# A change to a kernel

A Trainium2 kernel in raw Bass. Each change is traced through the code before it is run; then its result is given, and at the end why.

## The inputs

From the reference program:

~~~python
kernel_name = 'mk_prb_d1_jaxref_r4_2d4126'
~~~

The reference program's inputs, by name, type and shape:

~~~text
L0_attn_x: float32 [8, 512, 256]
L0_attn_W_q: float32 [256, 256]
L0_attn_b_q: float32 [256]
L0_attn_W_k: float32 [256, 256]
L0_attn_b_k: float32 [256]
L0_attn_W_v: float32 [256, 256]
L0_attn_b_v: float32 [256]
L0_attn_W_o: float32 [256, 256]
L0_attn_b_o: float32 [256]
L0_attn_rel_k_table: float32 [5, 16]
L0_attn_rel_v_table: float32 [5, 16]
L0_ffn_W_r: float32 [256, 256]
L0_ffn_W_k: float32 [256, 256]
L0_ffn_W_v: float32 [256, 256]
L0_ffn_mu_r: float32 [256]
L0_ffn_mu_k: float32 [256]
~~~

## The kernel

This version passes the check below. Parts that the changes do not touch are left out, as marked.

~~~python
from contextlib import ExitStack
import numpy as np
import concourse.bass as bass
from concourse import mybir
F32 = mybir.dt.float32
F16 = mybir.dt.float16
F32R = mybir.dt.float32r
I32 = mybir.dt.int32
ALU = mybir.AluOpType
ACT = mybir.ActivationFunctionType
P = 128
HEADS, HD = 16, 16
CH = 2
GROUP = 4
STEPS = 8
SLOTS = 8
LEAD = 3
SCALE = 0.25
M_UNIT = 64.0
TWO_UNITS = float(np.full(2, M_UNIT, np.float16).view(np.float32)[0])
MASKED = -1e30
HIGH_BITS = -4096
EPS = 1e-5
ROOT_GUESS = 0x5F3759DF
NEWTON = 3
KEY_AT = [768, 0, 512, 384]
HEAD_COLS = 1280
FILLS = [
    [(0, 0, 0)],
    [(0, 1, 0), (0, 3, 384)],
    [(1, 0, 0)],
    [(1, 1, 0), (1, 3, 384)],
    [(0, 2, 0), (1, 2, 256)],
]
FILL_SLOT = {0: 0, 1: 1, 3: 2, 4: 3, 6: 4}
MAX_BANK = [n % 3 for n in range(STEPS * SLOTS - 1)] + [1]
JOBS = [
    ("xf", 0, 1, 0, 0, [0]),
    ("xf", 1, 1, 1, 1, [3]),
    ("heads", 2, -1, 0, 0, [4]),
    ("ffn_v", 1, 0, 0, 1, [5, 6, 7, 8]),
    ("q", 0, 1, 0, 0, [9, 9, 10, 10, 11, 11]),
    ("m", 1, 0, 0, 1, [11]),
    ("k", 0, 1, 0, 1, [13, 13, 14, 14, 15, 15]),
    ("q", 1, 1, 1, 0, [16, 16, 17, 17, 19, 19]),
    ("heads", 3, -1, 1, 1, [20]),
    ("k", 1, 1, 1, 0, [21, 21, 22, 22, 23, 23]),
    ("m", 2, 0, 1, 1, [25]),
    ("v", 0, 1, 0, 1, [28, 29, 30, 30]),
    ("pairs", 0, 1, 0, 0, [29]),
    ("band", 0, 1, 0, 0, [31]),
    ("yT", 0, -1, 0, 0, [33]),
    ("yT", 1, -1, 1, 1, [35]),
    ("heads", 0, 0, 2, 1, [37]),
    ("o", 0, -1, 0, 0, [37, 38, 39, 39]),
    ("o", 1, -1, 1, 1, [40, 41, 42, 43]),
    ("m", 3, 0, 2, 0, [41]),
    ("v", 1, 1, 1, 0, [43, 44, 45, 45]),
    ("ffn_k", 0, 1, 0, 1, [46, 46, 46, 47, 47, 47]),
# ... lines 60 to 66 left out
BANK_OF = {(what, which): bank for what, which, _, _, bank, _ in JOBS}
class Batch:
    def __init__(self, offset, register=None):
        self.offset, self.register = offset, register
    def __add__(self, n):
        return Batch(self.offset + n, self.register)
    def __sub__(self, n):
        return self + -n
    @property
    def parity(self):
        return self.offset % 2
    def real(self, batches):
        return self.register is not None or 0 <= self.offset < batches
    def is_first(self, offset):
        return self.register is None and self.offset == offset
    def index(self):
        return self.offset if self.register is None else self.register * 2 + self.offset
class Count:
    def __init__(self, sem, n, first, unit=1):
        self.sem, self.n, self.first, self.unit = sem, n, first, unit
    def after(self, it, pos):
        fixed = (self.n * (it.offset - self.first[0]) + pos - self.first[1] + 1) * self.unit
        if it.register is None:
            return self.sem, max(fixed, 0)
        assert fixed > 0, "an event before the first, in the loop"
        return self.sem, it.register * (2 * self.n * self.unit) + fixed
    def happened(self, it, pos):
        return it.register is not None or (it.offset, pos) >= self.first
def rwkv_attention_block(nc, x, W_q, b_q, W_k, b_k, W_v, b_v, W_o, b_o, rel_k, rel_v, W_r, W_fk, W_fv,
                         mu_r, mu_k, out):
    BATCHES, SEQ, E = x.shape
    TB = SEQ // P
    NG = HEADS // GROUP
# ... lines 100 to 102 left out
    with ExitStack() as ctx:
        def sb(name, shape, dt=F32):
            return ctx.enter_context(nc.sbuf_tensor(name, shape, dt))
        def sem(name):
            return ctx.enter_context(nc.semaphore(name))
# ... lines 108 to 119 left out
        key_mask = sb("key_mask", [P, SEQ])
        x_nat = [sb(f"x_nat{i}", [P, TB, E]) for i in range(2)]
        w_sum = [sb(f"w_sum{i}", [P, TB, E]) for i in range(2)]
        stats = sb("stats", [P, TB, 6])
        mean_var = sb("mean_var", [P, TB, 2])
        rstd, var_eps, root_a, root_b, neg_mean = (sb(n, [P, TB]) for n in ("rstd", "var_eps", "root_a", "root_b", "neg_mean"))
        turns = sb("turns", [P, TB * E])
        xn = turns[:, :].rearrange("p (t n) -> p t n", n=E)
        pair_rows = turns[:, 0:SEQ]
        yT = turns[:, :].rearrange("p (c n) -> p c n", n=SEQ)
        xf = sb("xf", [P, CH, SEQ + 1])
        dx = sb("dx", [P, CH, SEQ])
        xr = sb("xr", [P, CH, SEQ])
        xk = dx
        x_high, x_low = (sb(n, [P, CH, SEQ], F32R) for n in ("x_high", "x_low"))
        cut = sb("cut", [P, SEQ])
# ... lines 136 to 157 left out
        mT = sb("mT", [HEADS, P], F16)
        band_arg = [sb(f"band_arg{g}", [P, 2, GROUP, TB]) for g in range(NG)]
        band_exp = [sb(f"band_exp{g}", [P, 2, GROUP, TB]) for g in range(NG)]
        band_sum = sb("band_sum", [P, GROUP, TB])
        band_a = sb("band_a", [P, TB, GROUP, HD])
        band_b = sb("band_b", [P, TB, GROUP, HD])
        band_v = sb("band_v", [P, TB, GROUP, HD])
        oT = sb("oT", [P, SEQ])
        denom = sb("denom", [P, TB, GROUP])
        inv = sb("inv", [P, TB, GROUP])
        num = sb("num", [P, TB, GROUP, HD])
        y = sb("y", [P, TB, E])
        split_q = [nc.dram_tensor(f"split_q{c}", (2 * P, SEQ), F16, kind="Internal").ap() for c in range(CH)]
        split_k = [nc.dram_tensor(f"split_k{c}", (2 * P, SEQ), F16, kind="Internal").ap() for c in range(CH)]
        bank = [ctx.enter_context(nc.psum_tensor(f"bank{i}", [P, 512], F32)) for i in range(8)]
        max_bank, fill_bank, o_bank, spare = bank[0:3], bank[3:5], bank[5], bank[6:8]
        weights_in = [sem(f"w_{n}_in") for n in ("q", "k", "v", "o", "ffn")]
        rows_in = sem("rows_in")
        consts_ready, vconsts_ready, turned_weights, cols_made = (
            sem(n) for n in ("consts_ready", "vconsts_ready", "turned_weights", "cols_made"))
        weights_taken, cols_taken, rows_ready, zeros_ready, w_halved = (
            sem(n) for n in ("weights_taken", "cols_taken", "rows_ready", "zeros_ready", "w_halved"))
        pool_waited, dve_waited, sp_waited = sem("pool_waited"), sem("dve_waited"), sem("sp_waited")
        def count(name, n, first, unit=1):
            return Count(sem(name), n, first, unit)
        x_loaded = count("x_loaded", 1, (-2, 0), 16)
        ln_step = count("ln_step", 2, (-2, 0))
        centred = count("centred", TB, (-2, 0))
        root_step = count("root_step", 3 * NEWTON + 3, (-2, 0))
        xn_made = count("xn_made", 1, (-2, 0))
        xn_turned = count("xn_turned", 2, (-1, 0))
        xf_stored = count("xf_stored", 2, (-1, 0))
        q_made = count("q_made", 2, (-1, 0))
        q_taken = count("q_taken", 2, (-1, 0))
        q_low = count("q_low", 2, (-1, 0))
        k_made = count("k_made", 2, (-1, 0))
        k_high = count("k_high", 2, (-1, 0))
        k_low = count("k_low", 2, (-1, 0))
        k_taken = count("k_taken", 2, (-1, 0))
        split_stored = [count(f"split_stored{c}", 4, (-1, 0), 16) for c in range(CH)]
        stack_loaded = [count(f"stack_loaded{g}", 6, (0 if g == 3 else -1, 0), 16) for g in range(NG)]
        pairs_summed = count("pairs_summed", 1, (-1, 0))
        pairs_taken = count("pairs_taken", 1, (-1, 0))
        band_turned = count("band_turned", 1, (-1, 0))
        band_taken = count("band_taken", 1, (-1, 0))
        v_made = count("v_made", 2, (-1, 0))
        v_taken = count("v_taken", 2, (-1, 0))
        v_own_made = count("v_own_made", 2, (-1, 0))
        v_shifted = count("v_shifted", 3, (-1, 0), 16)
        dx_made = count("dx_made", 2, (-1, 0))
        x_halved = count("x_halved", 2, (-1, 0))
        x_high_made = count("x_high_made", 2, (-1, 0))
        xk_high_made = count("xk_high_made", 2, (-1, 0))
        x_rested = count("x_rested", 2, (-1, 0))
        xk_halved = count("xk_halved", 2, (-1, 0))
# ... lines 213 to 230 left out
        m_copied = count("m_copied", 4, (-1, 3))
        m_row = [count(f"m_row{g}", 1, (-1 if g == 0 else 0, 0), 16) for g in range(NG)]
        scored = count("scored", 40, (0, 0))
        probs_made = count("probs_made", 40, (0, 0))
# ... lines 235 to 250 left out
        def spare_free(job, it):
            n, at, bank = job - 1, it, JOBS[job][4]
            while True:
                if n < 0:
                    n, at = n + len(JOBS), at - 1
                what, _, ahead, pos, b, _ = JOBS[n]
                if b == bank and (at.offset < -1 or (at + ahead).real(BATCHES)):
                    return last_read[what].after(at, pos)
                n -= 1
        def iterations(eng, body):
            for b in (-2, -1, 0):
                body(Batch(b))
            with eng.Fori(0, 3) as i:
                body(Batch(1, i))
                body(Batch(2, i))
            for b in (7, 8):
                body(Batch(b))
        def has_ln(it):
            return it.register is not None or it.offset <= 6
        def max_target(it, s):
            return (it, s + LEAD) if s + LEAD < STEPS else (it + 1, s + LEAD - STEPS)
        def max_back(n):
            back = 1
            while MAX_BANK[n - back] != MAX_BANK[n]:
                back += 1
            return back
        SETTLE = {1: (0, 1), 3: (0, 2), 5: (0, 3), 7: (1, 0)}
        TAIL = {0: (-1, 2), 2: (-1, 3), 4: (0, 0), 6: (0, 1)}
        TAKE = (5, 21, 38, 51)
        BAND = {1: (-1, 3), 3: (0, 0), 5: (0, 1), 7: (0, 2)}
# ... lines 281 to 283 left out
        def _(sp):
            def load_weights():
                for n, (src, dst) in enumerate(((W_q, w_whole[0]), (W_k, w_whole[1]), (W_v, w_v), (W_o, w_o))):
                    sp.dma_start(dst[:, :, :], src.rearrange("(c p) n -> p c n", p=P)).then_inc(weights_in[n], 16)
                for n, src in enumerate((W_r, W_fk, W_fv)):
                    sp.dma_start(probs[0][:, n, 0:CH * E].rearrange("p (c n) -> p c n", c=CH),
                                 src.rearrange("(c p) n -> p c n", p=P)).then_inc(weights_in[4], 16)
# ... lines 291 to 306 left out
            def store_split(it, c):
                for n, (src, dst, half, ready) in enumerate((
                        (qh, split_q, 0, q_taken), (ql, split_q, 1, q_low),
                        (kh, split_k, 0, k_high), (kl, split_k, 1, k_low))):
                    if n == 0 and (it.register is not None or it.offset >= 0):
                        for g in (2 * c, 2 * c + 1):
                            sp.wait_ge(*stack_loaded[g].after(it if g == 3 else it - 1, 5))
                            sp.sem_inc(sp_waited, 1)
                    sp.wait_ge(*ready.after(it, c))
                    sp.dma_start(dst[c].rearrange("(h l e) t -> h l e t", l=2, e=HD)[:, half, :, :],
                                 src[:, c, :]).then_inc(split_stored[c].sem, 16)
            def body(it):
# ... lines 319 to 321 left out
                if has_ln(it):
                    if it.register is not None or it.offset > -2:
                        sp.wait_ge(*ln_step.after(late, 0))
                        sp.sem_inc(sp_waited, 1)
                    if it.register is not None or it.offset >= 0:
# ... lines 327 to 329 left out
                    sp.dma_start(x_nat[it.parity][:, :, :], x_rows[bass.ds(where, 1)].rearrange("o p t e -> p (o t) e")
                                 if it.register is not None else x_rows[where]).then_inc(x_loaded.sem, 16)
                if it.is_first(-2):
                    load_weights()
# ... lines 334 to 340 left out
                if late.real(BATCHES):
                    for j in range(2):
                        sp.wait_ge(*summed.after(it, j))
                        at = late.index()
                        dst = (out_rows[bass.ds(at, 1)].rearrange("o p t e -> p (o t) e")
                               if it.register is not None else out_rows[at])
                        sp.dma_start(dst[:, 2 * j:2 * j + 2, :], w_sum[late.parity][:, 2 * j:2 * j + 2, :]).then_inc(out_stored[j].sem, 16)
                if nxt.real(BATCHES):
                    sp.wait_ge(*v_taken.after(it, 1))
# ... lines 350 to 360 left out
        def _(pool):
# ... lines 362 to 386 left out
            def split_q_low(it, c):
                pool.wait_ge(*q_taken.after(it, c))
                pool.wait_ge(*split_stored[c].after(it - 1, 3))
                nc.gpsimd.tensor_tensor(ql[:, c, :], qf[:, c, :], qh[:, c, :], ALU.subtract).then_inc(q_low.sem, 1)
            def split_k_low(it, c):
                pool.wait_ge(*k_high.after(it, c))
                pool.wait_ge(*split_stored[c].after(it - 1, 3))
                nc.gpsimd.tensor_tensor(kl[:, c, :], kf[:, c, :], kh[:, c, :], ALU.subtract).then_inc(k_low.sem, 1)
            def body(it):
                nxt = it + 1
                for s in range(STEPS):
                    if s == 0 and nxt.real(BATCHES):
                        for c in range(CH):
                            pool.wait_ge(*x_high_made.after(it, c))
                            nc.gpsimd.tensor_tensor(x_low[:, c, :], xf[:, c, 1:SEQ + 1], x_high[:, c, :].bitcast(F32),
                                                    ALU.subtract).then_inc(x_rested.sem, 1)
                        for c in range(CH):
                            pool.wait_ge(*xf_stored.after(it, c))
                            if c == 0:
                                pool.wait_ge(*ffn_k_made.after(it - 1, 1))
                            nc.gpsimd.tensor_tensor(dx[:, c, :], xf[:, c, 0:SEQ], xf[:, c, 1:SEQ + 1],
                                                    ALU.subtract).then_inc(dx_made.sem, 1)
                    if s == 1 and it.real(BATCHES):
                        pool.wait_ge(*ffn_v_taken.after(it, 0))
# ... lines 411 to 440 left out
                    if s == 4 and nxt.real(BATCHES):
                        for c in range(CH):
                            pool.wait_ge(*xk_high_made.after(it, c))
                            nc.gpsimd.tensor_tensor(x_low[:, c, :], xk[:, c, :], x_high[:, c, :].bitcast(F32),
                                                    ALU.subtract).then_inc(xk_rested.sem, 1)
                    if s in BAND and (it + BAND[s][0]).real(BATCHES):
                        at, g = it + BAND[s][0], BAND[s][1]
# ... lines 448 to 460 left out
                        nc.gpsimd.tensor_tensor(band_a[:, :, :, :], own, e_own.unsqueeze(3).to_broadcast(wide),
                                                ALU.mult).then_inc(band_step.sem, 1)
                        nc.gpsimd.tensor_tensor(band_b[:, :, :, :], prev, e_prev.unsqueeze(3).to_broadcast(wide),
                                                ALU.mult).then_inc(band_step.sem, 1)
                        pool.wait_ge(*band_step.after(at, 3 * pos + 2))
                        nc.gpsimd.tensor_tensor(band_v[:, :, :, :], band_a[:, :, :, :], band_b[:, :, :, :],
# ... lines 467 to 482 left out
        def _(act):
# ... lines 484 to 491 left out
            def take_weights():
                for n, dst in enumerate((w_rT, w_whole[2], w_fvT)):
                    act.wait_ge(turned_weights, n + 1)
                    nc.scalar.activation(dst[:, :, :], bank[3 + n][:, :].rearrange("p (c n) -> p c n", c=CH),
                                         ACT.Copy, scale=0.5 if dst is w_fvT else 1.0).then_inc(weights_taken, 1)
            def take_cols():
                act.wait_ge(cols_made, 1)
                nc.scalar.activation(cols[:, :, :], o_bank[:, 0:12].rearrange("p (a c) -> p a c", c=CH),
                                     ACT.Copy).then_inc(cols_taken, 1)
                act.wait_ge(cols_taken, 1)
            def take_gate(it, j):
                act.wait_ge(*gate_made.after(it, j))
                act.wait_ge(*ffn_added.after(it if j else it - 1, 1 - j))
                nc.scalar.activation(gate[:, 2 * j:2 * j + 2, :],
                                     spare[BANK_OF["gate", j]][:, :].rearrange("p (t n) -> p t n", t=2),
                                     ACT.Tanh, scale=0.5).then_inc(gate_taken.sem, 1)
            def body(it):
                nxt, late = it + 1, it - 1
                for s in range(STEPS):
                    for k in range(SLOTS):
                        n = SLOTS * s + k
                        if k == 0 and s in TAIL and (it + TAIL[s][0]).real(BATCHES):
# ... lines 514 to 516 left out
                            nc.scalar.activation(oT[:, :], o_bank[:, :], ACT.Copy).then_inc(o_taken.sem, 1)
                        if n == 5 and it.is_first(-1):
                            take_cols()
                        if n == 8 and it.is_first(-1):
                            take_weights()
                        if n in (1, 4) and nxt.real(BATCHES):
# ... lines 523 to 528 left out
                        if n in (3, 6, 35, 37) and nxt.real(BATCHES):
                            c = int(n in (6, 37))
                            halved, done = (x_halved, x_high_made) if n < 8 else (xk_halved, xk_high_made)
                            act.wait_ge(*halved.after(it, c))
                            act.wait_ge(*(ffn_k_made.after(late, 1) if n < 8 else k_made.after(it, 1)))
                            nc.scalar.activation(x_high[:, c, :], cut[:, :],
                                                 ACT.Copy).then_inc(done.sem, 1)
                        if s in SETTLE and n == {1: 12, 3: 26, 5: 42, 7: 59}[s] and (it + SETTLE[s][0]).real(BATCHES):
                            at, g = it + SETTLE[s][0], SETTLE[s][1]
                            act.wait_ge(*m_turned.after(at, g - 1))
                            before = (at, g - 1) if g else (at - 1, 3)
                            act.wait_ge(*m_row[before[1]].after(before[0] - (before[1] == 0), 0))
                            nc.scalar.activation(mT[:, :], spare[BANK_OF["m", g]][0:HEADS, 0:P // 2].bitcast(F16),
# ... lines 542 to 566 left out
                            nc.scalar.activation(pair_rows[:, :], spare[BANK_OF["pairs", 0]][:, :],
                                                 ACT.Copy).then_inc(pairs_taken.sem, 1)
                        if n == 32 and nxt.real(BATCHES):
                            act.wait_ge(*band_turned.after(it, 0))
                            nc.scalar.activation(band[nxt.parity][:, :, :, :].rearrange("p t a (c h) -> p (t a c) h", h=8),
                                                 spare[BANK_OF["band", 0]][:, :].rearrange("p (g w) -> p g w", w=32)[:, :, 0:8],
                                                 ACT.Copy).then_inc(band_taken.sem, 1)
                        if s in SETTLE and (it + SETTLE[s][0]).real(BATCHES):
                            at, g = it + SETTLE[s][0], SETTLE[s][1]
                            if k == 3:
                                act.wait_ge(*band_shifted.after(at, g - 1))
                                act.wait_ge(*band_values.after(at - 1, g + 1))
                                nc.scalar.activation(band_exp[g][:, :, :, :], band_arg[g][:, :, :, :], ACT.Exp,
                                                     scale=SCALE).then_inc(band_exped.sem, 1)
                        if n in (34, 36) and late.real(BATCHES):
                            c = (n - 34) // 2
                            act.wait_ge(*y_turned.after(it, c))
                            if nxt.real(BATCHES):
                                act.wait_ge(*band_taken.after(it, 0))
                            nc.scalar.activation(yT[:, c, :], spare[BANK_OF["yT", c]][:, :],
                                                 ACT.Copy).then_inc(yT_stored.sem, 1)
                        if n in (48, 54) and nxt.real(BATCHES):
                            c = (n - 48) // 6
                            act.wait_ge(*ffn_k_made.after(it, c))
                            act.wait_ge(*ffn_k_taken.after(late, c))
                            nc.scalar.activation(ffn_act[:, c, :], spare[BANK_OF["ffn_k", c]][:, :],
                                                 ACT.Relu).then_inc(relu_made.sem, 1)
                        if n in range(44, 49) and has_ln(it):
                            if n < 44 + TB:
                                t = n - 44
                                if t == 0:
                                    act.wait_ge(*ln_step.after(it, 1))
                                    if nxt.real(BATCHES):
                                        act.wait_ge(*band_turned.after(it, 0))
                                    if late.real(BATCHES):
                                        act.wait_ge(*o_made.after(it, 1))
                                nc.scalar.activation(xn[:, t, :], x_nat[it.parity][:, t, :], ACT.Identity,
                                                     bias=neg_mean[:, t:t + 1]).then_inc(centred.sem, 1)
                            if n > 44:
                                t = n - 45
                                act.wait_ge(*centred.after(it, t))
                                last = nc.scalar.activation(xn[:, t, :], xn[:, t, :], ACT.Copy, scale=rstd[:, t:t + 1])
                                if t == TB - 1:
                                    last.then_inc(xn_made.sem, 1)
                        if n == 57 and nxt.real(BATCHES):
                            take_gate(it, 0)
                        if k in FILL_SLOT and it.real(BATCHES):
                            f, g, i0 = FILL_SLOT[k], s // 2, 2 * (s % 2)
                            b, parts = (5 * s + f) % 2, FILLS[f]
                            act.wait_ge(*scored.after(it, 5 * s + f))
                            if f == 0 and s % 2 == 0:
                                act.wait_ge(*o_added.after(it, g - 1))
                            if f == 4:
                                dst = probs[g % 2][:, i0:i0 + 2, KEY_AT[2]:KEY_AT[2] + 256]
                                src = fill_bank[b][:, :].rearrange("p (h w) -> p h w", h=2)
                            else:
                                h, j, _ = parts[0]
                                dst = probs[g % 2][:, i0 + h, KEY_AT[j]:KEY_AT[j] + 512]
                                src = fill_bank[b][:, :]
                            nc.scalar.activation(dst, src, ACT.Exp, scale=SCALE).then_inc(probs_made.sem, 1)
                if nxt.real(BATCHES):
                    take_gate(it, 1)
            iterations(act, body)
        @block.vector
        def _(dve):
            def make_rows():
                dve.wait_ge(rows_in, 8 * 16)
                per_head = "p (h d) -> p h d"
                first_rel = rel_row[:, 0, :].unsqueeze(1).to_broadcast([1, HEADS, HD])
                nc.vector.tensor_tensor(rows[0:1, 1, :].rearrange(per_head, d=HD),
                                        b_k_row[:, :].rearrange(per_head, d=HD), first_rel, ALU.add)
                for n, r in ((2, 2), (3, 1)):
                    nc.vector.tensor_tensor(rows[0:1, n, :].rearrange(per_head, d=HD),
                                            rel_row[:, r, :].unsqueeze(1).to_broadcast([1, HEADS, HD]), first_rel,
                                            ALU.subtract)
                nc.vector.tensor_scalar(rows[0:1, 4:6, :], mu_rows[:, :, :], -1.0, 1.0, ALU.mult,
                                        ALU.add).then_inc(rows_ready, 1)
            def add_value_biases():
                per_head = "p (h d) -> p h d"
                for r in range(3):
                    wide = lambda n: rel_v_all[:, n, :].unsqueeze(1).to_broadcast([P, HEADS, HD])
                    first = wide(2) if r == 2 else b_v_all[:, :].rearrange(per_head, d=HD)
                    nc.vector.tensor_tensor(v_bias[:, r, :].rearrange(per_head, d=HD), first, wide(r % 2),
                                            ALU.subtract if r == 2 else ALU.add).then_inc(vconsts_ready, 1)
            def halve_weights(n):
                whole, high, low = w_whole[n], w_high[n], w_low[n]
                if n > 0:
                    dve.wait_ge(*x_high_made.after(Batch(-1), 1))
                part = cut[:, :].rearrange("p (c n) -> p c n", c=CH)
                nc.vector.tensor_scalar(part.bitcast(I32), whole[:, :, :].bitcast(I32), HIGH_BITS, None,
                                        ALU.bitwise_and).then_inc(w_halved, 1)
                dve.wait_ge(w_halved, 3 * n + 1)
                nc.vector.tensor_copy(high[:, :, :], part).then_inc(w_halved, 1)
                dve.wait_ge(w_halved, 3 * n + 2)
                nc.vector.tensor_tensor(low[:, :, :], whole[:, :, :], high[:, :, :].bitcast(F32),
                                        ALU.subtract).then_inc(w_halved, 1)
            def halve_x(it, c, src, made, done):
                dve.wait_ge(*(x_high_made if made is xf_stored else xk_high_made).after(it, c - 1))
                if made is xf_stored:
                    dve.wait_ge(*xf_stored.after(it, c))
                else:
                    dve.wait_ge(*mixed.after(it, 2 + c))
                nc.vector.tensor_scalar(cut[:, :].bitcast(I32), src.bitcast(I32), HIGH_BITS, None,
                                        ALU.bitwise_and).then_inc(done.sem, 1)
            def finish_setup():
                dve.wait_ge(vconsts_ready, 3)
                dve.wait_ge(consts_ready, 15)
                dve.wait_ge(cols_taken, 1)
            def take_heads(it, s):
                at, g = it + TAIL[s][0], TAIL[s][1]
                src = spare[BANK_OF["heads", g]][:, :].rearrange("p (t h d) -> p t h d", t=TB, h=GROUP)
                dve.wait_ge(*heads_turned.after(at, g + 2))
                dve.wait_ge(*band_values.after(at, g + 1))
                dve.wait_ge(*y_made.after(at, g + 1))
                nc.vector.tensor_tensor(denom[:, :, :], src[:, :, :, HD],
                                        band_sum[:, :, :].rearrange("p h t -> p t h"),
                                        ALU.add).then_inc(head_step.sem, 1)
                nc.vector.tensor_tensor(num[:, :, :, :], src[:, :, :, 0:HD], band_v[:, :, :, :],
                                        ALU.add).then_inc(heads_taken.sem, 1)
            def invert(it, s):
                at, g = it + TAIL[s][0], TAIL[s][1]
                dve.wait_ge(*head_step.after(at, 2 * g + 4))
                nc.vector.reciprocal(inv[:, :, :], denom[:, :, :]).then_inc(head_step.sem, 1)
            def normalise(it, s):
                at, g = it + TAIL[s][0], TAIL[s][1]
                dve.wait_ge(*heads_taken.after(at, g + 2))
                dve.wait_ge(*head_step.after(at, 2 * g + 5))
                nc.vector.tensor_tensor(y[:, :, GROUP * g * HD:GROUP * (g + 1) * HD].rearrange("p t (h d) -> p t h d", d=HD),
                                        num[:, :, :, :], inv[:, :, :].unsqueeze(3).to_broadcast([P, TB, GROUP, HD]),
                                        ALU.mult).then_inc(y_made.sem, 1)
            def root_step_at(it, n):
                bits = mybir.dt.int32
                dve.wait_ge(*(root_step.after(it, n - 1) if n else ln_aggr.after(it, 0)))
                if n == 0:
                    nc.vector.tensor_scalar(neg_mean[:, :], mean_var[:, :, 0], -1.0, None, ALU.mult)
                    made = nc.vector.tensor_scalar(var_eps[:, :], mean_var[:, :, 1], EPS, None, ALU.add)
                elif n == 1:
                    made = nc.vector.tensor_scalar(root_a[:, :].bitcast(bits), var_eps[:, :].bitcast(bits), 1, None,
                                                   ALU.logical_shift_right)
                elif n == 2:
                    made = nc.vector.tensor_scalar(rstd[:, :].bitcast(bits), root_a[:, :].bitcast(bits), -1,
                                                   ROOT_GUESS, ALU.mult, ALU.add)
                elif n % 3 == 0:
                    made = nc.vector.scalar_tensor_tensor(root_a[:, :], rstd[:, :], -0.5, rstd[:, :], ALU.mult, ALU.mult)
                elif n % 3 == 1:
                    made = nc.vector.tensor_tensor(root_b[:, :], root_a[:, :], var_eps[:, :], ALU.mult)
                else:
                    made = nc.vector.scalar_tensor_tensor(rstd[:, :], root_b[:, :], 1.5, rstd[:, :], ALU.add, ALU.mult)
                made.then_inc(root_step.sem, 1)
                if n == 3 * NEWTON + 2:
                    dve.wait_ge(*root_step.after(it, n))
                    dve.sem_inc(ln_step.sem, 1)
            def settle_max(it, s):
                at, g = it + SETTLE[s][0], SETTLE[s][1]
                apart = beside[:, :, GROUP * g:GROUP * (g + 1)].rearrange("p t h -> p h t")
                dve.wait_ge(*max_taken.after(at, 8 * (2 * g + 1 - LEAD) + 7))
                if g == 0:
                    dve.wait_ge(*beside_made.after(at - 1, 2))
                nc.vector.scalar_tensor_tensor(m16[g][:, :, :], mx[g][:, :, :], -1.0 / M_UNIT, apart,
                                               ALU.mult, ALU.min).then_inc(m_rounded.sem, 1)
            def prepare_band(it, n):
                scores = band[(it + 1).parity]
                if n == 0:
                    dve.wait_ge(*band_taken.after(it, 0))
                    made = nc.vector.memset(scores[0:1, 0, 1, :], MASKED)
                elif n == 1:
                    dve.wait_ge(*beside_made.after(it, 0))
                    made = nc.vector.tensor_tensor(beside[:, :, :], scores[:, :, 0, :], scores[:, :, 1, :], ALU.max)
                else:
                    dve.wait_ge(*beside_made.after(it, 1))
                    made = nc.vector.tensor_scalar(beside[:, :, :], beside[:, :, :], -1.0 / M_UNIT, None, ALU.mult)
                made.then_inc(beside_made.sem, 1)
            def shift_band(it, s):
                at, g = it + SETTLE[s][0], SETTLE[s][1]
                pair = band[at.parity][:, :, :, GROUP * g:GROUP * (g + 1)]
                dve.wait_ge(*m_rounded.after(at, g - 1))
                dve.wait_ge(*band_exped.after(at - 1, g - 1))
                for n in range(2):
                    last = nc.vector.scalar_tensor_tensor(band_arg[g][:, n], m16[g][:, :, :], M_UNIT,
                                                          pair[:, :, n, :].rearrange("p t h -> p h t"),
                                                          ALU.mult, ALU.add)
                last.then_inc(band_shifted.sem, 1)
            def body(it):
                nxt, late = it + 1, it - 1
                for s in range(STEPS):
                    for k in range(SLOTS):
                        n = SLOTS * s + k
                        if it.is_first(-1):
                            if n == 0:
                                make_rows()
# ... lines 757 to 774 left out
                        if n in (9, 62) and (it + n // 62).real(BATCHES):
                            at, j, pos = (it, 1, 0) if n == 9 else (nxt, 0, 1)
                            dve.wait_ge(*ffn_v_made.after(it, pos))
                            dve.wait_ge(*gate_taken.after(at - 1, j))
                            half = gate[:, 2 * j:2 * j + 2, :]
                            nc.vector.scalar_tensor_tensor(half, half, 1.0,
                                                           spare[BANK_OF["ffn_v", j]][:, :].rearrange("p (t n) -> p t n", t=2),
                                                           ALU.add, ALU.mult).then_inc(ffn_v_taken.sem, 1)
                        if n in (18, 19, 26, 27) and nxt.real(BATCHES):
                            c, part = (n - 18) // 8, (n - 18) % 8
                            if part == 0:
                                dve.wait_ge(*k_high.after(it, c))
                                dve.wait_ge(*q_taken.after(it, c))
                                dve.wait_ge(*pairs_summed.after(late, 0))
                                dve.wait_ge(*v_shifted.after(late, 2))
                                nc.vector.scalar_tensor_tensor(band_prod[:, 0, c, :], kf[:, c, :], cols[:, 2, c:c + 1],
                                                               qf[:, c, :], ALU.add, ALU.mult)
                            else:
                                nc.vector.scalar_tensor_tensor(band_prod[:, 1, c, 1:SEQ], kf[:, c, 0:SEQ - 1],
                                                               cols[:, 3, c:c + 1], qf[:, c, 1:SEQ],
                                                               ALU.add, ALU.mult).then_inc(k_taken.sem, 1)
                        if n in (2, 5) and nxt.real(BATCHES):
                            c = n // 5
                            halve_x(it, c, xf[:, c, 1:SEQ + 1], xf_stored, x_halved)
                        if n in (34, 35) and nxt.real(BATCHES):
                            c = n - 34
                            halve_x(it, c, xk[:, c, :], None, xk_halved)
                        if n in (13, 15, 28, 30) and nxt.real(BATCHES):
                            c = (13, 15, 28, 30).index(n) % 2
                            dst, row = (xr, 4) if n < 28 else (xk, 5)
                            dve.wait_ge(*dx_made.after(it, c))
                            if n >= 28:
                                dve.wait_ge(*mixed.after(it, c))
                            nc.vector.scalar_tensor_tensor(dst[:, c, :], dx[:, c, :], cols[:, row, c:c + 1],
                                                           xf[:, c, 1:SEQ + 1], ALU.mult,
                                                           ALU.add).then_inc(mixed.sem, 1)
                        if n in (31, 32, 46, 47) and nxt.real(BATCHES):
                            j, r = (n - 31) // 15, (n - 31) % 15
                            src = spare[BANK_OF["v", j]][:, :].rearrange("p (t h d) -> p t h d", t=2, h=HEADS)
                            if r == 0:
                                dve.wait_ge(*v_made.after(it, j))
                            if n == 31:
                                dve.wait_ge(*pairs_summed.after(it, 0))
                            ts = slice(2 * j, 2 * j + 2)
                            dst = (v0[nxt.parity][:, ts, :, 0:HD],
                                   v_next[:, ts, :].rearrange("p t (h d) -> p t h d", d=HD))[r]
                            bias = v_bias[:, r, :].rearrange("p (h d) -> p h d", d=HD).unsqueeze(1)
                            last = nc.vector.tensor_tensor(dst, src, bias.to_broadcast([P, 2, HEADS, HD]), ALU.add)
                            if r == 1:
                                last.then_inc(v_taken.sem, 1)
                        if n in (40, 44) and late.real(BATCHES):
                            j = (n - 40) // 4
                            dve.wait_ge(*o_made.after(it, j))
                            dve.wait_ge(*ffn_added.after(late, 0))
                            w = w_sum[late.parity][:, 2 * j:2 * j + 2, :]
                            nc.vector.tensor_tensor(w, w,
                                                    spare[BANK_OF["o", j]][:, :].rearrange("p (t n) -> p t n", t=2),
                                                    ALU.add).then_inc(summed.sem, 1)
                        if n in (49, 55) and nxt.real(BATCHES):
                            c = (n - 49) // 6
                            dve.wait_ge(*relu_made.after(it, c))
                            nc.vector.scalar_tensor_tensor(ffn_act[:, c, :], spare[BANK_OF["ffn_k", c]][:, :], 0.0,
                                                           ffn_act[:, c, :], ALU.max, ALU.mult).then_inc(ffn_k_taken.sem, 1)
                        if n in (10, 11, 12, 14) and has_ln(it):
                            t = (10, 11, 12, 14).index(n)
                            if t == 0:
                                dve.wait_ge(*x_loaded.after(it, 0))
                            last = nc.vector.bn_stats(stats[:, t, :], x_nat[it.parity][:, t, :])
                            if t == TB - 1:
                                last.then_inc(ln_step.sem, 1)
                        if n == 17 and has_ln(it):
                            dve.wait_ge(*xn_made.after(late, 0))
                            dve.wait_ge(*ln_step.after(it, 0))
                            dve.sem_inc(dve_waited, 1)
                            for t in range(TB):
                                last = nc.vector.bn_aggr(mean_var[:, t, :], stats[:, t, :])
                            last.then_inc(ln_aggr.sem, 1)
                        if n in range(30, 30 + 3 * NEWTON + 3) and has_ln(it):
                            root_step_at(it, n - 30)
                        if n in (51, 52, 53) and nxt.real(BATCHES):
                            prepare_band(it, n - 51)
                        at, pair = max_target(it, s)
                        if at.real(BATCHES):
                            g, i, qb = pair // 2, 2 * (pair % 2) + k // 4, TB - 1 - k % 4
                            width = P * (qb + 1)
                            dve.wait_ge(*max_scored.after(it, 8 * s + k))
                            dve.sem_inc(dve_waited, 1)
                            nc.vector.tensor_tensor_reduce(out=max_bank[MAX_BANK[n]][:, 0:width], in0=max_bank[MAX_BANK[n]][:, 0:width],
                                                           in1=key_mask[:, SEQ - width:SEQ], scale=1.0,
                                                           scalar=MASKED, op0=ALU.add, op1=ALU.max,
                                                           accum_out=mx[g][:, i, qb:qb + 1]).then_inc(max_taken.sem, 1)
            ln_aggr = count("ln_aggr", 1, (-2, 0))
            iterations(dve, body)
        @block.tensor
        def _(pe):
            def turn_weights():
                pe.wait_ge(weights_in[4], 3 * 16)
                pe.wait_ge(cols_taken, 1)
                for n in range(3):
                    for ci in range(CH):
                        for di in range(CH):
                            at = E * di + P * ci
                            last = nc.tensor.transpose(bank[3 + n][:, E * ci + P * di:E * ci + P * (di + 1)],
                                                       probs[0][:, n, at:at + P], ident[:, :])
                    last.then_inc(turned_weights, 1)
            def turn_rows():
                pe.wait_ge(rows_ready, 1)
                for r in range(6):
                    for c in range(CH):
                        last = nc.tensor.matmul(o_bank[:, CH * r + c:CH * r + c + 1], rows[0:1, r, P * c:P * (c + 1)],
                                                one[:, :], start=True, stop=True)
                last.then_inc(cols_made, 1)
# ... lines 887 to 906 left out
            def spare_work(it, job, n):
                what, which, ahead, pos, b, parts = JOBS[job]
                of, late, dst = it + ahead, it - 1, spare[b]
                token_blocks = dict(v=(w_v, xf, 1, v_made), o=(w_o, yT, 0, o_made), gate=(w_rT, xr, 0, gate_made),
                                    ffn_v=(w_fvT, ffn_act, 0, ffn_v_made))
                channel_blocks = dict(q=(0, q_made), k=(1, k_made), ffn_k=(2, ffn_k_made))
                if n == 0:
                    pe.wait_ge(*spare_free(job, it))
                if what in token_blocks:
                    if n == 0:
                        if what == "o":
                            pe.wait_ge(*yT_stored.after(it, 1))
                        if what == "ffn_v":
                            pe.wait_ge(*ffn_k_taken.after(it if which == 0 else late, 1))
                        if what == "gate":
                            pe.wait_ge(*mixed.after(it, 1))
# ... lines 923 to 926 left out
                    at = first + P * (2 * which + t)
                    last = nc.tensor.matmul(dst[:, E * t:E * (t + 1)], src[:, ci, at:at + P], weights[:, ci, :],
                                            start=(ci == 0), stop=(ci == CH - 1))
                    if n == 3:
                        last.then_inc(done.sem, 1)
                elif what in channel_blocks:
                    if n == 0:
                        pe.wait_ge(*(xk_rested if what == "ffn_k" else x_rested).after(it, 1))
                    w, done = channel_blocks[what]
                    ci, pair = n // 3, n % 3
                    weights = (w_high, w_high, w_low)[pair][w]
                    src = (x_high, x_low, x_high)[pair]
                    last = nc.tensor.matmul(dst[:, :], weights[:, ci, P * which:P * (which + 1)],
                                            src[:, ci, :], start=(n == 0), stop=(n == 3 * CH - 1))
                    if n == 3 * CH - 1:
# ... lines 942 to 952 left out
                elif what == "xf":
                    pe.wait_ge(*xn_made.after(late, 0))
                    for t in range(TB):
                        last = nc.tensor.transpose(dst[:, P * t:P * (t + 1)], xn[:, t, P * which:P * (which + 1)], ident[:, :])
# ... lines 957 to 975 left out
            def body(it):
                for s in range(STEPS):
                    for k in range(SLOTS):
# ... lines 979 to 981 left out
                        if at.real(BATCHES):
                            g, i, qb = pair // 2, 2 * (pair % 2) + k // 4, TB - 1 - k % 4
                            if pair % 2 == 0 and k == 0:
                                pe.wait_ge(*stack_loaded[g].after(at if g == 3 else at - 1, 5))
                            pe.wait_ge(*max_taken.after(it, 8 * s + k - max_back(8 * s + k)))
                            nc.tensor.matmul(max_bank[MAX_BANK[8 * s + k]][:, 0:P * (qb + 1)], q_stack[g][:, i, P * qb:P * (qb + 1)],
                                             k_stack[g][:, i, 0:P * (qb + 1)], start=True,
                                             stop=True).then_inc(max_scored.sem, 1)
                        if k in FILL_SLOT and it.real(BATCHES):
                            f, g, i0 = FILL_SLOT[k], s // 2, 2 * (s % 2)
                            b, parts = (5 * s + f) % 2, FILLS[f]
                            if f == 0 and s % 2 == 0:
                                pe.wait_ge(*m_row[g].after(it - 1 if g == 0 else it, 0))
                            pe.wait_ge(*probs_made.after(it, 5 * s + f - 2))
                            for h, j, col in parts:
# ... lines 997 to 1023 left out
_INS = ["L0_attn_x", "L0_attn_W_q", "L0_attn_b_q", "L0_attn_W_k", "L0_attn_b_k", "L0_attn_W_v", "L0_attn_b_v",
        "L0_attn_W_o", "L0_attn_b_o", "L0_attn_rel_k_table", "L0_attn_rel_v_table", "L0_ffn_W_r", "L0_ffn_W_k",
        "L0_ffn_W_v", "L0_ffn_mu_r", "L0_ffn_mu_k"]
def kernel(**inputs):
# ... lines 1028 to 1033 left out
    for name in _INS:
        a = _np.ascontiguousarray(inputs[name])
        arrays[f"in_{name}_dram"] = a
        args.append(nc.dram_tensor(f"in_{name}_dram", a.shape, _mybir.dt.from_np(a.dtype), kind="ExternalInput").ap())
    shape = inputs["L0_attn_x"].shape
    args.append(nc.dram_tensor("out_0_dram", shape, _mybir.dt.float32, kind="ExternalOutput").ap())
# ... lines 1040 to 1043 left out
~~~

## The check

Each version is built for the chip and then run in the instruction-level simulator with its race detector on. The run must end, and the outputs must be finite and agree with the reference within bounds. A version can fail by a data race, a semaphore race, a deadlock, NaN or inf, wrong values, a read of memory that it has not written, or a refusal by the build. The simulator fills memory that was never written with NaN and refuses most reads of bytes that still belong to an earlier tile. The race detector takes semaphore waits and drains, with what follows from them, as order. Queue order serves between TensorE's matmuls and transposes, except in the row-tile case below; on another engine it does not order a compute instruction's write after an earlier compute instruction's read, whatever the distance. It also counts as data races, when nothing orders them, two engines on one PSUM bank and 32-partition quadrant, reads included; two matmuls from different row tiles of one tiling mode into one bank and quadrant; and two Pool instructions in which different Q7 cores both read or both write the same 16 partitions, the cores being counted from each operand's start partition. A wait on an engine's compute instruction covers its earlier compute instructions. Most reads of SBUF or PSUM bytes last written under another tensor's name are refused, padding included.

## Change 1, to the kernel above

~~~diff
--- before.py
+++ after.py
@@ -27,9 +27,9 @@
 HEAD_COLS = 1280
 FILLS = [
     [(0, 0, 0)],
-    [(0, 1, 0), (0, 3, 384)],
+    [(0, 3, 384), (0, 1, 0)],
     [(1, 0, 0)],
-    [(1, 1, 0), (1, 3, 384)],
+    [(1, 3, 384), (1, 1, 0)],
     [(0, 2, 0), (1, 2, 256)],
 ]
 FILL_SLOT = {0: 0, 1: 1, 3: 2, 4: 3, 6: 4}
@@ -591,7 +591,7 @@
                             act.wait_ge(*ffn_k_taken.after(late, c))
                             nc.scalar.activation(ffn_act[:, c, :], spare[BANK_OF["ffn_k", c]][:, :],
                                                  ACT.Relu).then_inc(relu_made.sem, 1)
-                        if n in range(44, 49) and has_ln(it):
+                        if n in range(44, 49) and has_ln(it) and not it.is_first(-2):
                             if n < 44 + TB:
                                 t = n - 44
                                 if t == 0:
@@ -620,7 +620,7 @@
                                 dst = probs[g % 2][:, i0:i0 + 2, KEY_AT[2]:KEY_AT[2] + 256]
                                 src = fill_bank[b][:, :].rearrange("p (h w) -> p h w", h=2)
                             else:
-                                h, j, _ = parts[0]
+                                h, j, _ = parts[-1]
                                 dst = probs[g % 2][:, i0 + h, KEY_AT[j]:KEY_AT[j] + 512]
                                 src = fill_bank[b][:, :]
                             nc.scalar.activation(dst, src, ACT.Exp, scale=SCALE).then_inc(probs_made.sem, 1)
@@ -799,11 +799,12 @@
                         if n in (34, 35) and nxt.real(BATCHES):
                             c = n - 34
                             halve_x(it, c, xk[:, c, :], None, xk_halved)
-                        if n in (13, 15, 28, 30) and nxt.real(BATCHES):
-                            c = (13, 15, 28, 30).index(n) % 2
-                            dst, row = (xr, 4) if n < 28 else (xk, 5)
+                        mix_slots = (13, 15, 16, 17) if it.is_first(-1) else (13, 15, 28, 30)
+                        if n in mix_slots and nxt.real(BATCHES):
+                            c = mix_slots.index(n) % 2
+                            dst, row = (xr, 4) if n < mix_slots[2] else (xk, 5)
                             dve.wait_ge(*dx_made.after(it, c))
-                            if n >= 28:
+                            if n >= mix_slots[2]:
                                 dve.wait_ge(*mixed.after(it, c))
                             nc.vector.scalar_tensor_tensor(dst[:, c, :], dx[:, c, :], cols[:, row, c:c + 1],
                                                            xf[:, c, 1:SEQ + 1], ALU.mult,
@@ -830,6 +831,12 @@
                             nc.vector.tensor_tensor(w, w,
                                                     spare[BANK_OF["o", j]][:, :].rearrange("p (t n) -> p t n", t=2),
                                                     ALU.add).then_inc(summed.sem, 1)
+                        if n == 44 and it.is_first(-2):
+                            dve.wait_ge(*ln_step.after(it, 1))
+                            for t in range(TB):
+                                last = nc.vector.tensor_scalar(xn[:, t, :], x_nat[0][:, t, :], mean_var[:, t, 0:1],
+                                                               rstd[:, t:t + 1], ALU.subtract, ALU.mult)
+                            last.then_inc(xn_made.sem, 1)
                         if n in (49, 55) and nxt.real(BATCHES):
                             c = (n - 49) // 6
                             dve.wait_ge(*relu_made.after(it, c))
@@ -849,8 +856,9 @@
                             for t in range(TB):
                                 last = nc.vector.bn_aggr(mean_var[:, t, :], stats[:, t, :])
                             last.then_inc(ln_aggr.sem, 1)
-                        if n in range(30, 30 + 3 * NEWTON + 3) and has_ln(it):
-                            root_step_at(it, n - 30)
+                        root_slot = 18 if it.is_first(-1) else 30
+                        if n in range(root_slot, root_slot + 3 * NEWTON + 3) and has_ln(it):
+                            root_step_at(it, n - root_slot)
                         if n in (51, 52, 53) and nxt.real(BATCHES):
                             prepare_band(it, n - 51)
                         at, pair = max_target(it, s)
~~~

### Trace

1. Hunks in order.
   - FILLS: the two-part fills 1 and 3 list part j=3 (column 384) before j=1 (column 0). This touches fill_bank and the PE issue order.
   - ACT, n in 44..48: the centring and scaling of xn is skipped for it=-2. This touches xn (`turns`), `centred`, `xn_made`, x_nat, neg_mean and rstd.
   - ACT exp: `parts[0]` becomes `parts[-1]`, which affects h, j and the probs column.
   - DVE mix: in it=-1 the slots are 13, 15, 16, 17 instead of 13, 15, 28, 30. This touches xr, dx/xk and `mixed`.
   - DVE, new block at n=44 of it=-2: `tensor_scalar` from x_nat[0], mean_var and rstd into xn, incrementing `xn_made`.
   - DVE root steps: in it=-1 they start at n=18 instead of 30. This touches root_a, root_b, rstd, var_eps, neg_mean, `root_step` and `ln_step`.

2. FILLS and `parts[-1]`. Fill 1 is now [(0,3,384),(0,1,0)], so `parts[-1]` is (0,1,0): h=0, j=1, dst columns KEY_AT[1]=0 to 512. The old `parts[0]` was also (0,1,0). Fill 3 gives (1,1,0), again as before. Fills 0 and 2 have one part, so first and last coincide, and fill 4 takes its own branch. Key block 1 sits at columns 0 to 384 and block 3 at 384 to 512, matching KEY_AT[3]=384. The destination is unchanged.

3. Could the new order in the bank lose data? The matmul lines after `for h, j, col in parts:` are left out. By the Trainium skill's PSUM page, a first matmul clears only the has_written bits of the bank, not the data, so two complete groups on disjoint columns may come in either order. The printed columns are disjoint. Nothing printed makes this fail.

4. New DVE block in it=-2, its inputs. `last.then_inc(ln_step.sem, 1)` at n=14 gives ln_step=1. `bn_aggr` follows at n=17, and the root steps run at n=30..41 because root_slot is 30 for offset -2. At n=41 the code waits for root_step 12 and then does `dve.sem_inc(ln_step.sem, 1)`, giving 2. At n=44 `dve.wait_ge(*ln_step.after(it, 1))` asks for 2*0+1-0+1=2, which is met. rstd was written by the twelfth root step, already waited for; mean_var is earlier on the same engine and covered by that wait. x_nat[0] has parity -2 % 2 = 0 and was loaded under the x_loaded wait at n=10.

5. Operands of that block: mean_var[:, t, 0:1] and rstd[:, t:t+1] are fp32 [P,1] scalars of one dtype in SBUF, legal for the Vector engine. The result (x-mean)*rstd equals the ACT form, which adds neg_mean and then scales. Only the fourth instruction increments `xn_made`, once, so `xn_made.after(-2, 0)` = 1 is met for PE and for the DVE wait at n=17 of it=-1.

6. Overwrites after that block. mean_var is rewritten by `bn_aggr` at n=17 of it=-1, after `dve.wait_ge(*xn_made.after(late, 0))`, so the read is complete. rstd is rewritten later still. x_nat[0] is reloaded in it=0 behind `ln_step.after(late, 0)`, whose increment comes from a later DVE instruction and covers the reads. Those close.

7. Mix slots in it=-1. For n=13 and 15, c=0 and 1 into xr; for n=16 and 17, c=0 and 1 into xk=dx. At n=16 the wait `mixed.after(-1, 0)` asks for 1, and at n=17 for 2; xr c=1 gave the second at n=15. Each dx[:, c] overwrite is therefore behind the completed xr read of the same c. `dx_made` comes from Pool at s=0 and depends on xf_stored and x_high_made, which come from early slots of the same iteration. The later `halve_x` at n=34 and 35 still waits `mixed.after(it, 2 + c)`, with increments 3 and 4 already issued.

8. Root steps in it=-1 at n=18..29. Step 0 waits `ln_aggr.after(-1, 0)` = 2, with the increments of n=17 in it=-2 and it=-1. The `root_step` targets stay 12*1+n+1, and the issue order stays 0 to 11. DVE reaches no slot here whose producer depends on a later DVE slot because of the move, as far as the printed lines show.

9. The block removed from ACT: which increments left with it? In it=-2 each of n=44..47 ran `nc.scalar.activation(xn[:, t, :], ..., bias=neg_mean[:, t:t + 1]).then_inc(centred.sem, 1)`: four increments of `centred`. The DVE replacement increments only `xn_made`. Does the counter's origin move to match? `centred = count("centred", TB, (-2, 0))` is not in the diff, so first stays (-2, 0) with n=4.

10. Trip it=-1 on ACT, where `has_ln` is true (offset -1 <= 6) and `is_first(-2)` is false. n=44: t=0, the centring is issued and centred can reach 1. n=45: `if n < 44 + TB` holds, t=1, centred can reach 2. Then `if n > 44`, t=0: `act.wait_ge(*centred.after(it, t))`. The target is 4*(-1+2)+0-0+1=5. Only 2 increments have been issued. The next two, at n=46 and 47, stand behind this wait in ACT's own stream.

11. Could another instruction supply the missing counts? In the printed code only that ACT line increments `centred`. Before the change it=-2 gave 4 and the first two of it=-1 gave 6, so a wait for 5 was met with the exact t=0 event. The totals of the old code balance with no outside contributor. A hidden increment would have made those targets disagree with their events.

12. Consequences: ACT stops at n=45 of it=-1. `xn_made` then stays at 1. In it=0 DVE at n=17 waits `xn_made.after(-1, 0)` = 2 and PE's `xf` job waits for the same; the later gate and ReLU work also needs ACT. The other engines stop in turn and the run cannot end. This holds on every schedule, because the missing increments come after the wait in the same stream.

13. Weighing: the moved DVE work, the fill reorder and the new xn producer show no unordered access, and the new operands are legal. The certain fault is the lost four counts of `centred`, met in it=-1 before any output is stored. The forecast is a deadlock at `centred.after(it, t)`, with a target of 5 against at most 2.

Verdict before the run: it deadlocks (chance of passing: 3 in 100).

### Result

The version deadlocked.

~~~text
DeadlockException: Deadlock detected!
simulate(): machine quiescent with 11 timeline(s) still parked — deadlock:
  Core 0: ACT waits for an instruction of its own.
  The program has branches, so an instruction said to be still to come may never run.
  Core 0: ACT is stuck at I-1422 (Activation, kernel.py:608): centred (Sem120) is 2 and must be >= 5. ACT I-1423 (Activation, kernel.py:603) would add 1, but comes 1 instruction after this wait, on the same engine; 13 more instructions would add to it.
  Core 0: PL is stuck at I-513 (EventSemaphore, just before kernel.py:480): ffn_v_taken (Sem160) is 0 and must be >= 1. DVE I-2679 (TensorScalarPtr, kernel.py:780) would add 1, but comes 50 instructions after I-2622, where DVE is stuck; 7 more instructions would add to it.
  Core 0: DVE is stuck at I-2622 (TensorScalarPtr, kernel.py:843): relu_made (Sem155) is 0 and must be >= 1. ACT I-1431 (Activation, kernel.py:592) would add 1, but comes 6 instructions after I-1422, where ACT is stuck; 7 more instructions wo
~~~

## Trying a fix

Steps 9 and 10 found this: ACT I-1422 has `centred` at 2 and needs 5, since `first` is still (-2, 0) although ACT now centres first in it=-1. The repair must move that origin to (-1, 0); `xn_made` keeps its own, because DVE still increments it.

~~~diff
--- before.py
+++ after.py
@@ -183,5 +183,5 @@
         x_loaded = count("x_loaded", 1, (-2, 0), 16)
         ln_step = count("ln_step", 2, (-2, 0))
-        centred = count("centred", TB, (-2, 0))
+        centred = count("centred", TB, (-1, 0))
         root_step = count("root_step", 3 * NEWTON + 3, (-2, 0))
         xn_made = count("xn_made", 1, (-2, 0))
~~~

In it=-1 the targets become 1, 2, 3 and 4, the second issued beside the wait for the first, and each later trip adds four. The loop's targets also stay positive and drop by the same four. The only printed user is `centred.after(it, t)`. The remaining risk is a second fault behind the deadlock, in the moved DVE work or in the left-out matmul lines of the reordered fills; the printed waits order the moved work, so a pass is likely. Chance of passing: 88 in 100.

The patched version passed the check.

The pass confirms the count: with `first` at (-1, 0) the run ends with correct outputs (the patched version was not run on a chip). The patch cures the fault. It adds no wait and gives up no part of the change. The moved mix slots, the moved root steps and the reordered fills passed together; no run tested one of them alone.

## Why change 1 failed

The code's `Count.after` arithmetic decides the case: a counter's `first` must name the pass of its first increment. Before the change, the four centring activations of it=-2 kept `centred` in step with its origin. The printed code has no other instruction that increments it. A chip would hang too: the Trainium skill's PSUM page calls the ScalarE queue strict FIFO, so nothing behind the wait can run.

The trace in hindsight. Steps 9 and 10 decided it, and they hold.

Step 11 excluded a hidden contributor by arguing from balance. The result supports it: the 14 pending increments are the centring instructions still to come, two in it=-1, four in it=0 and eight in the loop body. Step 12's wait at n=17 of it=0 is not reached by the Vector engine, which parks earlier, at n=49 of it=-1; the step's own remark about ReLU work covers that.

Step 3 rested on left-out matmul lines, and step 7 took the `mixed` targets from a declaration that is not printed. The patched version keeps both the fill order and the moved mix slots and passes, which bears out their conclusions. No second fault showed behind the deadlock.

To carry over. When a change moves or skips work for one pass, list every semaphore the removed instructions incremented and recompute the later wait targets from each counter's declared first event. Where a counter's increments start a pass later, either its origin must move with them or the missing increments must be made elsewhere.
